# A change to a kernel

A Trainium2 kernel in raw Bass. Each change is traced through the code before it is run; then its result is given, and at the end why.

## The inputs

The reference program's inputs, by name, type and shape:

~~~text
L0_attn_a_u: float32 [16, 256, 128]
L0_attn_a_A_log: float32 [64]
L0_attn_a_D: float32 [128]
L0_attn_a_C_re: float32 [128, 64]
L0_attn_a_C_im: float32 [128, 64]
L0_attn_a_log_dt: float32 [128]
L0_attn_b_W_attn: float32 [768, 128]
L0_attn_b_W_proj: float32 [128, 512]
L0_ffn_Wg: float32 [128, 8]
L0_ffn_bg: float32 [8]
L0_ffn_W1: float32 [8, 128, 256]
L0_ffn_b1: float32 [8, 256]
L0_ffn_W2: float32 [8, 256, 128]
L0_ffn_b2: float32 [8, 128]
~~~

## The kernel

This version passes the check below. Parts that the changes do not touch are left out, as marked.

~~~python
import math
from contextlib import ExitStack
from dataclasses import dataclass
import numpy as np
import concourse.bass as bass
from concourse import mybir
F32 = mybir.dt.float32
F16 = mybir.dt.float16
U32 = mybir.dt.uint32
I32 = mybir.dt.int32
ALU = mybir.AluOpType
ACT = mybir.ActivationFunctionType
# ... lines 13 to 27 left out
GROUPS = D // 4
# ... lines 29 to 120 left out
def build_in(nc, dr, out, ctx):
    def sb(name, shape, dt=F32, of=ctx):
        return of.enter_context(nc.sbuf_tensor(name, shape, dt))
# ... lines 124 to 165 left out
    with ExitStack() as own:
# ... lines 167 to 175 left out
        neg_a, dt, z = sb("neg_a", [P, 1], of=own), sb("dt", [P, 2 * GROUPS], of=own), sb("z", [P, 2 * GROUPS], of=own)
# ... lines 177 to 232 left out
    s_cols, s_small, s_forward, s_taps, s_inverse, s_w1, s_w2, s_expw, s_attw = (sem(n) for n in (
# ... lines 234 to 248 left out
    half_ready = sem("minus_half_set")
    dt_ready, z_ready, leaped, weight_zeroed, weight_ready, gridded, gridded_too, powered, tapped = (sem(n) for n in (
        "neg_a_dt", "z_ready", "leaped", "weight_zeroed", "weight_ready", "gridded", "gridded_by_gpsimd", "powered",
# ... lines 252 to 319 left out
    def vector_norm_tiles(e, norm, i, x, t0, n):
        e.wait_ge(norm.rstd, i + 1)
        for t in range(t0, t0 + n):
            last = e.tensor_scalar(normed[:, t, :], x[:, t, :], meanvar[:, t, 0:1], rstd[:, t:t + 1],
                                   ALU.subtract, ALU.mult)
# ... lines 325 to 343 left out
    def gpsimd_conv_offset(e, ch):
        tiles = slice(ch * CONV_TILES, (ch + 1) * CONV_TILES)
        e.tensor_scalar(offset[:, tiles], meanvar[:, tiles, 0], -1.0, None, ALU.mult).then_inc(conv_negated, 1)
        e.wait_ge(conv_norm.rstd, ch + 1)
        e.wait_ge(conv_negated, ch + 1)
        e.tensor_tensor(offset[:, tiles], offset[:, tiles], rstd[:, tiles], ALU.mult).then_inc(offset_ready, 1)
# ... lines 350 to 355 left out
    def fold(e, ch, n, op):
        halves = normed[:, ch * CONV_TILES:(ch + 1) * CONV_TILES, :].rearrange("p (b h) m -> p h b m", h=HALVES)
        return e.tensor_tensor(folded[:, ch % 2, n, :].rearrange("p (b m) -> p b m", m=D), halves[:, 0], halves[:, 1], op)
    def wait_to_fold(e, ch):
        e.wait_ge(conv_normed, ch + 1)
        if ch >= 2:
            e.wait_ge(transformed, 4 * (ch - 1))
    def vector_fold_first(e):
        wait_to_fold(e, 0)
        fold(e, 0, 0, ALU.add).then_inc(fold_first, 1)
        fold(e, 0, 1, ALU.subtract).then_inc(fold_first, 1)
    def gpsimd_fold(e, ch):
        wait_to_fold(e, ch)
        fold(e, ch, 0, ALU.add).then_inc(summed_up, 1)
    def vector_fold(e, ch):
        wait_to_fold(e, ch)
        fold(e, ch, 1, ALU.subtract).then_inc(differed, 1)
    def sync_loads(e):
        def load_x(i):
            tiles = slice(i * CONV_TILES, (i + 1) * CONV_TILES)
            e.dma_start(stream[:, tiles, :], x_tiles[:, tiles, :]).then_inc(s_x[i], 16)
        e.dma_start(tap_cols[:], dr["tap_cols"]).then_inc(s_cols, 16)
        load_x(0)
        e.dma_start(eye[:], dr["c_eye"]).then_inc(s_small, 16)
        e.dma_start(skip_d[:], dr["L0_attn_a_D"].rearrange("(a n) -> a n", a=1)).then_inc(s_small, 16)
        e.dma_start(forward[:], dr["c_forward"]).then_inc(s_forward, 16)
        load_x(1)
        e.dma_start(taps[:], dr["c_taps"]).then_inc(s_taps, 16)
        e.dma_start(w1_whole[:], w1_rows).then_inc(s_w1, 16)
        load_x(2)
        e.dma_start(inverse[:], dr["c_inverse"]).then_inc(s_inverse, 16)
        e.dma_start(w2_whole[:], w2_rows).then_inc(s_w2, 16)
        load_x(3)
        e.dma_start(wg[:], dr["L0_ffn_Wg"]).then_inc(s_expw, 16)
        e.dma_start(bg[:], dr["L0_ffn_bg"].rearrange("(a n) -> a n", a=1).to_broadcast([P, EXPERTS]))\
         .then_inc(s_expw, 16)
        e.dma_start(expert_no[:], dr["c_expert"]).then_inc(s_expw, 16)
        e.dma_start(b1[:], dr["b1_cols"]).then_inc(s_expw, 16)
        e.dma_start(b2[:], dr["L0_ffn_b2"]).then_inc(s_expw, 16)
        e.dma_start(b2_whole[:], dr["b2_blocks"]).then_inc(s_expw, 16)
        e.dma_start(wqkv[:], dr["w_attn_cols"]).then_inc(s_attw, 16)
        e.dma_start(wproj[:], dr["w_proj_rows"]).then_inc(s_attw, 16)
        e.dma_start(unseen[:].rearrange("p h j n -> p (h j n)"), dr["c_late"]).then_inc(s_attw, 16)
    def sync_keep(e):
        for ch in range(CONV_CHUNKS):
            tiles = slice(ch * CONV_TILES, (ch + 1) * CONV_TILES)
            e.wait_ge(conv_out, HALVES * (ch + 1))
            e.dma_start(kept_x[:, tiles], stream[:, tiles]).then_inc(s_kept, 16)
    log_dt, tap_ramp = tap_cols[:, 2 * GROUPS:4 * GROUPS], tap_cols[:, 4 * GROUPS:4 * GROUPS + QUARTER]
    def scalar_taps(e):
        e.wait_ge(s_cols, 16)
        e.activation(neg_a[:], tap_cols[:, 4 * GROUPS + QUARTER:], ACT.Exp)
        e.activation(dt[:], log_dt, ACT.Exp).then_inc(dt_ready, 1)
        e.wait_ge(z_ready, 1)
        for q in range(QUARTERS):
            last = e.activation(leap[:, q, :], z[:], ACT.Exp, scale=float(QUARTER * q))
        last.then_inc(leaped, 1)
        for i, (lo, hi) in enumerate(GRIDS):
            if i + 1 == len(GRIDS):
                e.wait_ge(tapped, 1)
                e.copy(tap_rows[:, 0:LANES, :].rearrange("p g l -> p (g l)"), bank(6)).then_inc(rows_first, 1)
            e.wait_ge(gridded, i + 1)
            piece = powers[:, lo:hi, :].rearrange("p n l -> p (n l)")
            e.activation(piece, piece, ACT.Exp).then_inc(powered, 1)
        e.wait_ge(tapped, 2)
        e.copy(tap_rows[:, LANES:, :].rearrange("p g l -> p (g l)"), bank(7)).then_inc(rows_second, 1)
        e.wait_ge(taps_turned, 2)
        for r in range(2):
            last = e.copy(*ktap_move(1, r))
        last.then_inc(ktap_copied, 1)
        scalar_conv_normed(e, 0)
    def ktap_move(s, r):
        turned = psum[QUARTER * s:QUARTER * (s + 1), 4 * BANK:6 * BANK]
        summed = turned.rearrange("p (g n s j h r) -> p n s r j h g", n=2, s=2, j=2, h=HALVES, r=2)[:, 0]
        placed = ktap[QUARTER * r:QUARTER * (r + 1)].rearrange("p h (s j g) -> p s j h g", s=2, j=2)
        return placed[:, s], summed[:, s, r]
    def grid(e, i):
        lo, hi = GRIDS[i]
        return e.tensor_tensor(powers[:, lo:hi, :],
                               z[:, lo:hi].rearrange("p (n a) -> p n a", a=1).to_broadcast([P, hi - lo, QUARTER]),
# ... lines 436 to 446 stand in the diff
            rows = slice(j * STATES, (j + 1) * STATES)
            last = e.tensor_tensor(weight[rows, :, 0, :, j, :], leap[rows].rearrange("p q (g s) -> p g s q", s=2),
# ... lines 449 to 454 stand in the diff
        vector_conv_bn(e, 1)
        e.wait_ge(taps_turned, 2)
        for r in range(2):
            last = e.tensor_copy(*ktap_move(0, r))
        last.then_inc(ktap_moved, 1)
        e.wait_ge(s_small, SMALL)
        e.wait_ge(ktap_moved, 1)
        e.wait_ge(ktap_copied, 1)
        e.tensor_tensor(ktap[0:1, 0, :], ktap[0:1, 0, :], skip_d[:], ALU.add).then_inc(skip_added, 1)
        vector_conv_aggr(e, 1)
        vector_conv_stats(e, 2)
        vector_fold_first(e)
        for i, (lo, hi) in enumerate(((0, 4), (4, 5))):
            e.wait_ge(khat_up, i + 1)
            e.tensor_copy(khat[:, lo:hi, :].rearrange("p k m -> p (k m)"), bank(7 - i)[:, 0:(hi - lo) * P])\
             .then_inc(khat_copied, 1)
    def tensor_taps(e):
        e.wait_ge(weight_ready, 1)
        for g in range(GROUPS):
            for i, (lo, _) in enumerate(GRIDS):
                if lo == 2 * g:
                    e.wait_ge(powered, i + 1)
            lane, at = g % LANES, g // LANES * 2 * QUARTER
            last = e.matmul(psum[SLOT * lane:SLOT * (lane + 1), 6 * BANK + at:6 * BANK + at + 2 * QUARTER],
                            weight[:, g].rearrange("p z s j q -> p (z s j q)"),
                            powers[:, 2 * g:2 * (g + 1), :].rearrange("p s l -> p (s l)"), start=True, stop=True)
            if g % (GROUPS // 2) == GROUPS // 2 - 1:
                last.then_inc(tapped, 1)
        e.wait_ge(s_small, SMALL)
        for half, landed in enumerate((rows_first, rows_second)):
            e.wait_ge(landed, 1)
            for n in range(LANES * half, LANES * (half + 1)):
                last = e.transpose(psum[:, 4 * BANK + n * P:4 * BANK + (n + 1) * P], tap_rows[:, n, :], eye[:])
            last.then_inc(taps_turned, 1)
        e.wait_ge(s_taps, 16)
        e.wait_ge(skip_added, 1)
        for i, (lo, hi) in enumerate(((0, 4), (4, 5))):
            for k in range(lo, hi):
                for h in range(HALVES):
                    last = e.matmul(bank(7 - i)[:, (k - lo) * P:(k - lo + 1) * P], taps[:, h, k * P:(k + 1) * P],
                                    ktap[:, h, :], start=(h == 0), stop=(h == HALVES - 1))
            last.then_inc(khat_up, 1)
        for pos in range(4):
            tensor_forward(e, 0, pos)
    w1_flat, w2_flat = (w[:].rearrange("p e h -> p (e h)") for w in (w1_whole, w2_whole))
    qkv_flat = mixed[:, TILES - (SETS + 2):TILES, :].rearrange("p t m -> p (t m)")
    CUTS = [(flat, [cut[:, k].rearrange("p e h -> p (e h)") for k in range(2)])
            for flat, cut in ((w1_flat, w1), (w2_flat, w2), (qkv_flat, wqkv_parts))]
    def scalar_scale(e, whole, source, landed, count):
        e.wait_ge(landed, count)
        e.mul(whole, source, WSCALE).then_inc(scaled, 1)
    def scalar_cut(e, i, whole):
        e.wait_ge(scaled, i + 1)
        e.copy(CUTS[i][1][0], whole).then_inc(high_cut, 1)
    def scalar_conv(e):
        scalar_conv_normed(e, 1)
        scalar_scale(e, w1_flat, w1_flat, s_w1, 16)
        scalar_cut(e, 0, w1_flat)
        scalar_conv_normed(e, 2)
        scalar_scale(e, w2_flat, w2_flat, s_w2, 16)
        scalar_cut(e, 1, w2_flat)
        scalar_conv_normed(e, 3)
        scalar_scale(e, qkv_flat, wqkv[:], s_attw, ATTW)
        scalar_cut(e, 2, qkv_flat)
        e.wait_ge(s_expw, EXPW)
        e.mul(wg_parts[:, 0:EXPERTS], wg[:], WG_SCALE).then_inc(wg_high, 1)
        e.mul(b2_whole[:], b2_whole[:], B2_SCALE).then_inc(b2_scaled, 1)
        e.wait_ge(b2_scaled, 1)
        e.copy(b2_parts[:], b2_whole[:]).then_inc(b2_high, 1)
        e.wait_ge(s_small, SMALL)
        e.copy(eye_half[:], eye[:])
        scalar_route_normed(e, 0)
    def gpsimd_cut_biases(e):
        low = slice(COMB, 2 * COMB)
        e.wait_ge(b2_high, 1)
        e.tensor_tensor(b2_parts[low, :], b2_whole[low, :], b2_parts[low, :], ALU.subtract).then_inc(b2_cut, 1)
    def vector_cut_routing(e):
        e.wait_ge(wg_high, 1)
        e.scalar_tensor_tensor(out=wg_parts[:, EXPERTS:], in0=wg[:], scalar=WG_SCALE, in1=wg_parts[:, 0:EXPERTS],
                               op0=ALU.mult, op1=ALU.subtract).then_inc(wg_cut, 1)
# ... lines 535 to 555 left out
    def vector_products(e, ch, f):
# ... lines 557 to 561 left out
        for n, (src, k) in enumerate(((re, f), (im, 2 + f), (re, 2 + f), (im, last_cos))):
            e.tensor_tensor(prod[:, f, n, :].rearrange("p (b m) -> p b m", m=D),
                            src.rearrange("p (b m) -> p b m", m=D),
                            khat[:, k:k + 1, :].to_broadcast([P, CONV_BATCHES, D]), ALU.mult)\
# ... lines 566 to 617 left out
    def gpsimd_route_offset(e, ch):
        tiles = slice(ch * FFN_TILES, (ch + 1) * FFN_TILES)
        e.tensor_scalar(offset[:, tiles], meanvar[:, tiles, 0], -1.0, None, ALU.mult).then_inc(mean_negated, 1)
        e.wait_ge(expert_norm.rstd, ch + 1)
        e.wait_ge(mean_negated, ch + 1)
        e.tensor_tensor(offset[:, tiles], offset[:, tiles], rstd[:, tiles], ALU.mult).then_inc(route_offset, 1)
# ... lines 624 to 641 left out
    def gpsimd_norm_tile(e, x, t):
        return e.tensor_scalar(normed[:, t, :], x[:, t, :], meanvar[:, t, 0:1], rstd[:, t:t + 1], ALU.subtract, ALU.mult)
# ... lines 644 to 704 left out
    def vector_top(e, m, ch):
# ... lines 706 to 711 left out
        else:
            made = bias_bank(m, ch)[:, 0:2 * FFN_TILES * EXPERTS].rearrange("p (t k e) -> p t k e", k=2, e=EXPERTS)
            e.scalar_tensor_tensor(out=logits[:, s], in0=made[:, :, 0], scalar=1.0 / WG_SCALE, in1=bias, op0=ALU.mult,
                                   op1=ALU.add).then_inc(logits_begun, 1)
            e.wait_ge(logits_begun, n - 1 if m is first else n - (2 if ch == 0 else 3) + 1)
            e.scalar_tensor_tensor(out=logits[:, s], in0=made[:, :, 1], scalar=1.0 / WG_SCALE, in1=logits[:, s],
                                   op0=ALU.mult, op1=ALU.add).then_inc(routed, 1)
# ... lines 719 to 731 left out
    def vector_pick(e, m, ch):
        n, s = m.at + ch, ch % 2
        at = STEPS * n
# ... lines 735 to 740 left out
        e.tensor_tensor(wpair[:, s, 1, :], wpair[:, s, 0, :], gap[:, s, :], ALU.mult).then_inc(routed, 1)
# ... lines 742 to 745 left out
    def vector_comb(e, m, ch):
        n, s = m.at + ch, ch % 2
        at = STEPS * n
        e.wait_ge(routed, at + 8)
        for k in range(2):
            last = e.tensor_tensor(pick[:, s, k], pick[:, s, k],
                                   wpair[:, s, k, :].rearrange("p (t a) -> p t a", a=1).to_broadcast(
                                       [P, FFN_TILES, EXPERTS]), ALU.mult)
# ... lines 754 to 762 left out
        e.tensor_scalar(comb_y[:, s], comb[:, s], 1.0 if m.whole else 1.0 / WSCALE, None, ALU.mult).then_inc(routed, 1)
# ... lines 764 to 800 left out
    def vector_base(e, m, ch):
# ... lines 802 to 804 left out
        e.scalar_tensor_tensor(out=m.y[:, t0:t0 + FFN_TILES, :], in0=bias_bank(m, ch).rearrange("p (t m) -> p t m", m=D),
                               scalar=1.0 if m.whole else 1.0 / B2_SCALE, in1=m.x[:, t0:t0 + FFN_TILES, :],
                               op0=ALU.mult, op1=ALU.add).then_inc(based, 1)
# ... lines 808 to 887 left out
    def vector_accumulate(e, m, ch, ex):
# ... lines 889 to 895 left out
        for t in range(FFN_TILES):
# ... lines 897 to 900 left out
            last = e.scalar_tensor_tensor(out=m.y[:, t0 + t, :], in0=down_place(m, ch, ex, t),
                                          scalar=comb_y[:, s, t, ex:ex + 1], in1=m.y[:, t0 + t, :], op0=ALU.mult,
# ... lines 903 to 927 left out
    def vector_range(e, step):
# ... lines 929 to 944 left out
        elif step == EXPERTS + 2:
# ... lines 946 to 949 left out
            e.scalar_tensor_tensor(out=within[:, 4:6], in0=extents[:, 4:6], scalar=W_MAX * WSCALE, in1=within[:, 4:6],
                                   op0=ALU.is_le, op1=ALU.mult)
            e.scalar_tensor_tensor(out=within[:, 0:3], in0=extents[:, 0:3], scalar=W_MAX * WSCALE, in1=within[:, 0:3],
                                   op0=ALU.is_le, op1=ALU.mult)
# ... lines 954 to 979 left out
        for at in (0, 2 * P):
# ... lines 981 to 1023 left out
        at = (KEYS, SETS + 2 + SWAPPED) if part == 0 else (SWAPPED, SETS + 2 + KEYS)
# ... lines 1025 to 1032 left out
    def vector_qk_high(e, b, j):
# ... lines 1034 to 1038 left out
        e.tensor_scalar(qk_places(b, j, 0), qk_source(b, j), 1.0 / WSCALE, None, ALU.mult).then_inc(hi_done, 1)
    def vector_qk_low(e, b, j):
        e.wait_ge(hi_done, 3 * b + j + 1)
        high = qk_places(b, j, 0) if j < 2 else parts[:, b % 2, 0, KEYS:KEYS + 1, :].to_broadcast([P, 2, SEQ])
        e.scalar_tensor_tensor(out=qk_places(b, j, 1), in0=qk_source(b, j), scalar=1.0 / WSCALE, in1=high, op0=ALU.mult,
# ... lines 1044 to 1093 left out
    def vector_v(e, b):
# ... lines 1095 to 1097 left out
        for place, source in v_moves(b):
            last = e.tensor_scalar(place, source, 1.0 / WSCALE, None, ALU.mult)
# ... lines 1100 to 1190 left out
    def vector_quads_normed(e, pair):
# ... lines 1192 to 1197 left out
        e.tensor_tensor(o_norm[:, :, :, HD * c:HD * (c + 2)].rearrange("p n i (t d) -> p t (n i) d", d=HD),
# ... lines 1199 to 1201 left out
                        ALU.mult).then_inc(o_normed, 1)
# ... lines 1203 to 1215 left out
    def vector_bounds(e, i, upper):
# ... lines 1217 to 1222 left out
        if upper:
            e.scalar_tensor_tensor(out=in_bounds[:], in0=rd, scalar=RDEN_MAX, in1=in_bounds[:], op0=ALU.is_le,
                                   op1=ALU.mult).then_inc(in_count, 1)
        else:
            e.scalar_tensor_tensor(out=in_bounds[:], in0=rd, scalar=RDEN_MIN, in1=in_bounds[:], op0=ALU.is_ge,
                                   op1=ALU.mult).then_inc(in_count, 1)
# ... lines 1229 to 1266 left out
    def vector_attended(e, b, h):
# ... lines 1268 to 1274 left out
        else:
            e.scalar_tensor_tensor(out=stream[:, tile, :], in0=project_place(b, h), scalar=1.0 / WSCALE,
                                   in1=mixed[:, tile, :], op0=ALU.mult, op1=ALU.add).then_inc(attn_done, 1)
# ... lines 1278 to 1507 left out
    def gpsimd_cut_projection(e, step):
        whole, parts_of = o_rows[:, 0].rearrange("p g t -> p (g t)"), wproj_parts[:].rearrange("p k g d -> p k (g d)")
        if step == 0:
            e.wait_ge(s_attw, ATTW)
            e.tensor_scalar(whole, wproj[:].rearrange("p g d -> p (g d)"), WSCALE, None, ALU.mult).then_inc(proj_scaled, 1)
# ... lines 1513 to 1662 left out
        if b and at in projects_at(b):
# ... lines 1664 to 1681 left out
        if at in NORM_AT:
# ... lines 1683 to 1711 left out
        if b and at in projects_at(b):
# ... lines 1713 to 1913 left out
    def vector_general(e):
# ... lines 1915 to 1917 left out
        with e.Fori(0, BH) as i:
# ... lines 1919 to 1926 left out
            e.tensor_scalar(shift[:], peak[:], -SCALE, None, ALU.mult).then_inc(l_v, 1)
# ... lines 1928 to 1930 left out
            e.tensor_tensor(weights[:], weights[:], inv_total[:].rearrange("p (n a) -> p n a", a=1).to_broadcast(
                [P, SETS * HALVES, SEQ]), ALU.mult).then_inc(l_v, 1)
# ... lines 1933 to 1979 left out
    def vector_program(e):
        vector_taps(e)
# ... lines 1982 to 2034 left out
~~~

## The check

Each version is built for the chip and then run in the instruction-level simulator with its race detector on. The run must end, and the outputs must be finite and agree with the reference within bounds. A version can fail by a data race, a semaphore race, a deadlock, NaN or inf, wrong values, a read of memory that it has not written, or a refusal by the build. The simulator fills memory that was never written with NaN and refuses most reads of bytes that still belong to an earlier tile.

## Change 1, to the kernel above

~~~diff
--- before.py
+++ after.py
@@ -436,11 +436,7 @@
                                tap_ramp.rearrange("p (a l) -> p a l", a=1).to_broadcast([P, hi - lo, QUARTER]), ALU.mult)
     def gpsimd_taps(e):
         e.memset(weight[:], 0.0).then_inc(weight_zeroed, 1)
-    def vector_taps(e):
-        e.wait_ge(dt_ready, 1)
-        e.tensor_scalar(z[:], dt[:], neg_a[:, 0:1], -1.0, ALU.mult, ALU.mult).then_inc(z_ready, 1)
-        e.wait_ge(z_ready, 1)
-        grid(e, 0).then_inc(gridded, 1)
+        e.wait_ge(s_cols, 16)
         e.wait_ge(leaped, 1)
         e.wait_ge(weight_zeroed, 1)
         for j in range(2):
@@ -449,6 +445,12 @@
                                    tap_cols[rows, 0:2 * GROUPS].rearrange("p (g s a) -> p g s a", s=2, a=1).to_broadcast(
                                        [STATES, GROUPS, 2, QUARTERS]), ALU.mult)
         last.then_inc(weight_ready, 1)
+        e.wait_ge(weight_ready, 1)
+    def vector_taps(e):
+        e.wait_ge(dt_ready, 1)
+        e.tensor_scalar(z[:], dt[:], neg_a[:, 0:1], -1.0, ALU.mult, ALU.mult).then_inc(z_ready, 1)
+        e.wait_ge(z_ready, 1)
+        grid(e, 0).then_inc(gridded, 1)
         for i in range(1, len(GRIDS)):
             grid(e, i).then_inc(gridded, 1)
         vector_conv_stats(e, 0)
~~~

### Trace

1. The diff, hunk by hunk.
 - Hunk 1 removes the header of `vector_taps`, its `dt_ready` wait, the `z` product, the `z_ready` wait and `grid(e, 0)` from between the memset and the `leaped` wait. It puts `e.wait_ge(s_cols, 16)` there, so the two `weight` products run in `gpsimd_taps`. Touched: `weight`, `leap`, `tap_cols`, `s_cols`, `leaped`, `weight_zeroed`, `weight_ready`.
 - Hunk 2 adds `e.wait_ge(weight_ready, 1)` after the products and restores `vector_taps`, now with grids 1 onward directly behind grid 0. Touched: `z`, `dt`, `neg_a`, `powers`, `gridded`.

2. Inputs of the moved product. It reads `leap[rows]`, written by four scalar Exp activations if QUARTERS is 4; `last.then_inc(leaped, 1)` sits on the last of them, and ScalarE is strict FIFO. GpSimd waits for `leaped` ≥ 1. It also reads `tap_cols[rows, 0:2 * GROUPS]`, written by the first DMA, which adds 16 to `s_cols`. The new wait asks for the full 16, and the Trainium skill says only the full count means all data landed. Both inputs close.

3. Does the product race with the memset on the same engine? The Trainium skill warns that consecutive Pool instructions are no barrier between Q7 cores. The memset increments `weight_zeroed`, and `e.wait_ge(weight_zeroed, 1)` still precedes the products. It closes there.

4. Does one increment on the j = 1 product cover j = 0? For j = 0 the rows start at 0; for j = 1 they start at STATES. The destinations differ in both rows and j, so neither product reads or overwrites the other. `last.then_inc(weight_ready, 1)` fires when all eight cores are done with the second instruction. Each core pops the same queue in order, and idle cores still send a dummy request, so a core answers for j = 1 only after its share of j = 0. The Trainium skill describes the per-Q7 queue as strict FIFO. The residual doubt is whether a core's j = 0 writes have drained when its dummy answer for j = 1 goes out; the skill does not state this outright. It stays a small risk.

5. Legality on GpSimd. `weight` is a matmul's stationary operand and `tap_cols` a DMA destination, so both are SBUF; `leap`, a scalar output, is likely SBUF too, its allocation being left out. No PSUM is involved. Each has a partition dim and three free dims (g, s, q), and the multiply is an ordinary elementwise `tensor_tensor`. The partition start comes from dim 0. No refusal is seen.

6. Consumer of `weight`. `tensor_taps` starts with `e.wait_ge(weight_ready, 1)`. The count reaches 1 once, now from GpSimd. The old increment moved with its instruction, so there are not two sources among the printed lines. The new self-wait also asks for 1.

7. Vector side. It loses the waits on `leaped` and `weight_zeroed`. Grid i reads `z`, behind `e.wait_ge(z_ready, 1)`, and `tap_ramp` from `tap_cols`, behind `dt_ready`, whose scalar producer waited `s_cols`. Grids 1 onward write separate ranges `powers[:, lo:hi, :]`; the scalar Exp on piece i waits `gridded` ≥ i + 1, so running the grids earlier exposes nothing. `gridded` still climbs 1, 2, and so on to `len(GRIDS)`.

8. Do later writes over the scoped buffers (`of=own`) lose an order? Previously vector's own `leaped` wait placed it after the scalar reads of `z`. Now vector reaches the same fact at `e.wait_ge(taps_turned, 2)`: that needs `rows_first` and `rows_second`, which need `tapped`, which needs `weight_ready`, which needs `leaped`. The GpSimd reads of `leap` and `tap_cols` lie before `weight_ready` too. GpSimd's own later writes stand behind the added `e.wait_ge(weight_ready, 1)`. Between the grids and `taps_turned`, vector runs `vector_conv_stats(e, 0)` and `vector_conv_bn(e, 1)`; their bodies and the address layout are left out, but their names point to statistics of the stream.

9. Is there a cycle? GpSimd waits for `leaped`; scalar gives it after `z_ready`; vector gives that after `dt_ready`; scalar gives that after `s_cols`. None of these waits on GpSimd. Tensor waits for `weight_ready` and `powered`. Scalar's last grid waits for `tapped` ≥ 1, as before, and that now rests on GpSimd, which waits for nothing later. The place of `gpsimd_taps` in its program is left out. Previously its memset already had to run before `weight_ready` could arrive, so whatever stands in front of it could not need the taps' results. It might need work that vector does after the grids, but vector used to block on `weight_zeroed` before that work and now waits less. No cycle closes.

10. Weighing. No fault is found. The riskiest new access is the GpSimd write to `weight` over its own memset, closed by `e.wait_ge(weight_zeroed, 1)`; its read of `tap_cols` is closed by the new `e.wait_ge(s_cols, 16)`. Remaining doubts are the one increment covering two Pool products and buffer sharing in unprinted lines, either of which would appear as a data race. The forecast is a pass.

Verdict before the run: it passes the check (chance of passing: 87 in 100).

### Result

The version passed the check. It also gave the right result on a Trainium2 chip.

## Why change 1 passed

A near version failed with a data race:

~~~text
RaceCondition: Serialization hazard (Pool instruction with Q7 core 0 reading SBUF partitions 64-79 then Pool instruction with Q7 core 4 reading SBUF partitions 64-79): the earlier instruction is Pool instruction #9 and engine Pool is only synchronized with Pool instructions through #6 when the current instruction issues; two Q7 cores both reading, or both writing, the same 16 SBUF partitions at the same time can corrupt data and hang the Pool engine (seen on trn2 hardware). Make the Pool engine wait for the earlier instruction's completion before it issues the current one.
Earlier instruction:
[cut]
~~~

From that version to this one:

~~~diff
--- before.py
+++ after.py
@@ -446,4 +446,5 @@
                                        [STATES, GROUPS, 2, QUARTERS]), ALU.mult)
         last.then_inc(weight_ready, 1)
+        e.wait_ge(weight_ready, 1)
     def vector_taps(e):
         e.wait_ge(dt_ready, 1)
~~~

The easiest place to break is after the `j = 1` product, which now runs on GpSimd with `rows = slice(j * STATES, (j + 1) * STATES)`. Its operands start part-way down the partitions; the message's numbers make that start likely 64. Pool cores are counted from an operand's start partition (a settled fact), so core 0 reads 64-79 there. A later Pool instruction starting at 0 gives 64-79 to core 4.

The near version's message reports that pair: core 0 in Pool instruction #9, then core 4, both reading 64-79, with Pool synchronized with itself only through #6. #9 is likely the `j = 1` product; the later instruction is not named. The message states the rule: two cores both reading, or both writing, the same 16 partitions at once can corrupt data and hang Pool. The Trainium skill adds that consecutive Pool instructions are no barrier between cores.

The only differing line, `e.wait_ge(weight_ready, 1)`, follows `last.then_inc(weight_ready, 1)` and makes Pool wait for that product's completion before it issues more work.

In front, `e.wait_ge(weight_zeroed, 1)` separates the products from the memset, and `e.wait_ge(s_cols, 16)` and `e.wait_ge(leaped, 1)` cover the inputs. In the original kernel these products ran on VectorE, so this Pool pair did not exist.

The trace in hindsight. Step 4 has one false premise: its doubt treats a core that served `j = 0` as idle and sending a dummy answer for `j = 1`, but cores are counted from the start partition and both slices have STATES rows, so the same cores serve both products. The pass was reached with the decisive hazard unnamed, however. Step 3 handled the memset against the products correctly, and steps 2 and 6 closed inputs and consumer. Step 8 came nearest: "GpSimd's own later writes stand behind the added" wait. That is true, but the near version failed on a pair of reads, by cores numbered from different start partitions, and step 10 ranked the memset as riskiest instead.

Steps 8 and 9 leaned on unprinted bodies, layout and Pool order. The pass settles for the simulator the doubts about one increment covering two products, buffer sharing and a cycle. The chip's right result shows one correct outcome, not that those orders always hold.

To carry over. When work on a partition slice starting above 0 moves to GpSimd, check that a Pool wait or an explicit drain covers its completion before an instruction with another start partition has a different core read the same 16 partitions that it reads, or write the same 16 that it writes.
